# A change to a kernel

A Trainium2 kernel in raw Bass for eight cores. Each change is traced through the code before it is run; then its result is given, and at the end why.

## The inputs

From the reference program:

~~~python
kernel_name = 'mk_sandwich_d1_jaxref_1024_9a4362'
~~~

The reference program's inputs, by name, type and shape, before any split over the cores:

~~~text
L0_attn_x: float32 [8, 4096, 1024]
L0_attn_W_qkv: float32 [1024, 3072]
L0_attn_W_o: float32 [1024, 1024]
L0_ffn_w1: float32 [4096, 1024]
L0_ffn_b1: float32 [4096]
L0_ffn_w2: float32 [1024, 4096]
L0_ffn_b2: float32 [1024]
L0_ffn_gamma: float32 [1024]
L0_ffn_beta: float32 [1024]
~~~

## The kernel

This version passes the check below. Parts that the changes do not touch are left out, as marked.

~~~python
import numpy as np
import contextlib
import itertools
import concourse.bass as bass
import concourse.mybir as mybir
# ... lines 6 to 17 stand in the diff
NWP = 32
NX = 5
def build(NT=4096):
    T = NT // 128
    assert T == 32
    nc = bass.Bass("TRN2", target_bir_lowering=False)
# ... lines 24 to 37 stand in the diff
    base = (nc.sbuf_base - SB_BYTES + 31) // 32 * 32
    def at(name, off, shape, dt):
        return nc.alloc_sbuf_tensor_at(name, [128] + shape, dt, offset=base + off).ap()
    O_WQKV = 0
    O_WO = O_WQKV + 49152
    O_W1 = O_WO + 16384
    O_W2 = O_W1 + 32768
    O_X = O_W2 + 32768
    O_LT = O_X + NX * 4096
    O_WQT = O_LT + 4096
    O_KSQ = O_WQT + 3072
    O_H1F = O_KSQ + 4096
    O_KT = O_H1F + 8192
    O_KF = O_KT + 4096
    O_QF = O_KF + 2048
    O_H1T = O_QF + 4096
# ... lines 54 to 62 left out
    assert O_ST + 1792 <= SB_BYTES
    wq = at("wq", O_WQKV, [8, 1024], BF16)
# ... lines 65 to 79 stand in the diff
    vt = at("vt", O_V, [1024], BF16)
    yf = at("yf", O_Y, [8, 128], BF16)
    sbd = at("sbd", O_SBD, [8, 128], BF16)
    scT = at("scT", O_SC, [2, 8, 128], BF16)
    ksq = at("ksq", O_KSQ, [1024], F32)
    junk = at("junk", O_SC, [512], BF16)
# ... lines 86 to 93 stand in the diff
    st = at("st", O_ST, [448], F32)
    iid = at("iid", O_KSQ, [128], I32)
# ... lines 96 to 117 stand in the diff
    khs, ksd, rk = cols(16), cols(16), cols(16)
    kcm = cols(32)
    nmo = cols(8)
    acc1, acc2, tot = cols(NWP), cols(NWP), cols(2)
    wraw = cols(2)
    wm, wms, th, nth = cols(2), cols(2), cols(2), cols(2)
    am1, dq1, s1, ss1 = cols(1), cols(4), cols(1), cols(4)
    amq, am2, dq2, s2 = cols(4), cols(1), cols(2), cols(1)
    bn5, mv5, sd5, r5, nb5 = cols(12), cols(4), cols(2), cols(2), cols(2)
    def c1(ap, i):
        return ap[:, i:i + 1]
    PP = [es.enter_context(nc.psum_tensor(f"pp{i}", [128, 1024], F32)) for i in range(3)]
    PZ = es.enter_context(nc.psum_tensor("pz", [128, 1024], F32))
    PM = PZ[:, 0:512]
    PT = PM.bitcast(BF16)
    PSS = PZ[:, 512:1024]
    slots = itertools.count()
    slot = {}
    for key in (("K", 0), ("V", 0), ("K", 1), ("Q", 0, 0), ("Q", 0, 1)):
# ... lines 137 to 173 left out
    def half(n, h):
        return PP[n % 3][:, h * 512:(h + 1) * 512]
    def sem(name):
        return es.enter_context(nc.semaphore(name))
    s_fr = [sem(f"pair_emptied{i}") for i in range(3)]
    def emptied(n, h=1):
        return 2 * (n // 3) + 1 + h
    def before(n, h=1):
        return 2 * (n // 3) - 1 + h
    s_xld = [sem(f"x_loaded{i}") for i in range(NX)]
    s_xst = [sem(f"x1_stored{i}") for i in range(NX)]
    s_ost = [sem(f"out_stored{i}") for i in range(NX)]
    s_kld = [sem(f"wk_loaded{i}") for i in range(8)]
    s_old = [sem(f"wo_loaded{i}") for i in range(8)]
    s_qld, s_vld = sem("wq_loaded"), sem("wv_loaded")
    s_kc, s_osum, s_oc = sem("wk_centred"), sem("wo_summed"), sem("wo_centred")
    s_b1 = [sem(f"b1_loaded{i}") for i in range(2)]
    s_seed = sem("b1_in_psum")
    s_cst, s_iota, s_S0 = sem("constants"), sem("iota"), sem("state_zero")
# ... lines 193 to 200 stand in the diff
    s_S = sem("state_out")
    s_wld = [sem(f"piece_loaded{i}") for i in range(12)]
    s_abs, s_absv, s_lt, s_q = sem("piece_summed"), sem("piece_summed_v"), sem("piece_lt"), sem("piece_quantized")
# ... lines 204 to 213 stand in the diff
    quants_in = [0] * 8 + [2, 3] * 4 + [3, 4] * 6 + [2]
    sums = iter([("sum", k, j) for k in range(2) for j in range(NWP)])
    quantizations = iter([("quant", k, j) for k in range(2) for j in range(NWP)])
    plan = []
# ... lines 218 to 220 left out
        plan.append([p for both in itertools.zip_longest(a, b) for p in both if p])
    last_sum = [max(i for i in range(T) if ("sum", k, NWP - 1) in plan[i]) for k in range(2)]
    assert all(p[0] == "sum" or last_sum[p[1]] + 3 <= i for i in range(T) for p in plan[i])
    pieces = [p for row in plan for p in row]
    assert len(pieces) == 4 * NWP
    place = {p: q for q, p in enumerate(pieces)}
    by_scalar = [0 if t == 0 else 1 if t % 2 == 0 else 4 for t in range(T)]
    by_vector = {p for t, row in enumerate(plan)
                 for p in [x for x in row if x[0] == "sum"][by_scalar[t]:]}
    nsum = [sum(1 for p in pieces[:q] if p[0] == "sum" and (p in by_vector) == (r in by_vector))
            for q, r in enumerate(pieces)]
    nqua = [sum(1 for p in pieces[:q] if p[0] == "quant") for q in range(len(pieces))]
# ... lines 233 to 239 stand in the diff
        if t + 1 < T:
            turns.append(("K", t + 1))
        if t + 3 < T and on_pe(t + 3):
# ... lines 243 to 249 stand in the diff
        return (pc[:, b] if b < 4 else pc2[:, b - 4]), s_wld[b]
    def piece_landed(q):
# ... lines 252 to 274 stand in the diff
        def proj_q(u):
            for g in range(2):
                n = nQ(u, g)
                PE.wait_ge(s_fr[n % 3], before(n))
# ... lines 279 to 288 stand in the diff
        def h1_ready(u):
# ... lines 290 to 296 stand in the diff
                PE.wait_ge(s_tout, turn_no["H", f])
            for j in range(8):
                mi = PE.transpose(PT[:, j * 128:(j + 1) * 128],
                                  h1t[:, j * 128:(j + 1) * 128], ident[:])
            mi.then_inc(s_turn, 1)
        def turn_k(u):
# ... lines 303 to 305 left out
            for j in range(8):
                mi = PE.transpose(PT[:, j * 128:(j + 1) * 128],
                                  kt[:, u % 2, j * 128:(j + 1) * 128], ident[:])
            mi.then_inc(s_turn, 1)
# ... lines 310 to 314 left out
        def scores(t, g):
            n = nSC(t, g)
            PE.wait_ge(s_fr[n % 3], before(n))
            for h in range(8 * g, 8 * g + 8):
                par, j = h % 2, h // 2
                a = par * 512 + (j - 4 * g) * 128
                mi = PE.matmul(pair(n)[:, a:a + 128],
# ... lines 322 to 325 left out
            mi.then_inc(s_sc, 1)
        def attend(t):
# ... lines 328 to 338 left out
            for g in range(2):
                PE.wait_ge(s_fr[nSC(t, g) % 3], emptied(nSC(t, g)))
                for h in range(8 * g, 8 * g + 8):
                    par, j = h % 2, h // 2
                    mi = PE.matmul(pair(n)[par * 64:par * 64 + 64, j * 128:(j + 1) * 128],
# ... lines 344 to 346 left out
                mi.then_inc(s_Y, 1)
        def state(t):
            for h in range(16):
                par, j = h % 2, h // 2
                mi = PE.matmul(PSS[par * 64:par * 64 + 64, j * 64:(j + 1) * 64],
# ... lines 352 to 355 left out
            mi.then_inc(s_upd, 1)
        def out_proj(t):
            n = nWO(t)
            PE.wait_ge(s_fr[nY(t) % 3], emptied(nY(t)))
            for h in range(2):
                PE.wait_ge(s_fr[n % 3], before(n, h))
                for kk in range(8):
                    if t == 0 and h == 0:
                        PE.wait_ge(s_oc, kk + 1)
                    mi = PE.matmul(half(n, h), lhsT=yf[:, kk, :],
                                   rhs=wo[:, kk, h * 512:(h + 1) * 512],
                                   start=(kk == 0), stop=(kk == 7))
                mi.then_inc(s_wo, 1)
# ... lines 369 to 383 stand in the diff
            for h in range(2):
                if t >= 1:
# ... lines 386 to 394 stand in the diff
        turn_h1(0)
        turn_h1(1)
# ... lines 397 to 399 left out
        proj(0, nV(0), wv, s_V)
# ... lines 401 to 406 left out
        for t in range(T):
            u = t + 1
            if 2 <= u < T:
# ... lines 410 to 417 stand in the diff
                    mean(k)
            PE.wait_ge(s_tout, turn_no["K", t] + 1)
# ... lines 420 to 448 left out
    def dve_program(V):
        def ln1(t):
            xb = xs[:, t % NX]
            V.wait_ge(s_xld[t % NX], 16 * (t // NX + 1))
# ... lines 453 to 487 left out
        def centre_wo(kk):
            if kk < 4:
                V.wait_ge(s_old[kk], 16)
                V.tensor_reduce(out=c1(nmo, kk), in_=wost[:, kk], axis=AX.X, op=ALU.add)
                V.drain()
                V.tensor_scalar(out=c1(nmo, kk), in0=c1(nmo, kk), scalar1=-1.0 / D,
                                scalar2=None, op0=ALU.mult)
                V.drain()
            else:
                V.wait_ge(s_osum, kk - 3)
            V.tensor_scalar(out=wo[:, kk], in0=wost[:, kk], scalar1=c1(nmo, kk),
                            scalar2=None, op0=ALU.add).then_inc(s_oc, 1)
        def masks(t):
            if t >= 1:
                V.wait_ge(s_Y, 2 * t)
            for g in range(2):
                n = nSC(t, g)
                V.wait_ge(s_sc, 2 * t + g + 1)
                V.tensor_tensor(
# ... lines 507 to 509 left out
                    op=ALU.mult).then_inc(s_fr[n % 3], 2)
        def k_sums(t):
            V.wait_ge(s_ksq, t + 1)
            V.tensor_reduce(out=khs, in_=ksq[:].rearrange("p (h e) -> p h e", e=64),
                            axis=AX.X, op=ALU.add).then_inc(s_ksr, 1)
        def v_scaled(t):
# ... lines 516 to 518 left out
            V.drain()
            V.wait_ge(s_V, 2 * t + 2)
            V.tensor_tensor(out=vt[:].rearrange("p (h e) -> p h e", e=64),
                            in0=pair(n).rearrange("p (h e) -> p h e", e=64),
                            in1=rk.unsqueeze(-1).broadcast_to([128, 16, 64]),
                            op=ALU.mult).then_inc(s_fr[n % 3], 2)
        def quant_piece(p):
# ... lines 526 to 537 stand in the diff
            q = place[p]
            buf, s_ld = piece_buf(q)
            V.wait_ge(s_ld, piece_landed(q))
            V.tensor_reduce(out=c1((acc1, acc2)[p[1]], p[2]), in_=buf, axis=AX.X, op=ALU.add,
                            apply_absolute_value=True).then_inc(s_absv, 1)
        def w_total(k):
            for s_done, mine in ((s_abs, False), (s_absv, True)):
                V.wait_ge(s_done, sum(1 for p in pieces if p[0] == "sum" and p[1] <= k
                                      and (p in by_vector) == mine))
            V.tensor_reduce(out=c1(tot, k), in_=(acc1, acc2)[k], axis=AX.X,
                            op=ALU.add).then_inc(s_tot, 1)
        def w_threshold(k):
# ... lines 550 to 552 left out
            V.drain()
# ... lines 554 to 559 left out
            V.drain().then_inc(s_th, 1)
        def front_a(t):
            V.wait_ge(s_xld[(T + t) % NX], 16 * ((T + t) // NX + 1))
# ... lines 563 to 565 left out
            V.scalar_tensor_tensor(out=h4[:], in0=xs[:, (T + t) % NX], scalar=c1(mv3, 2 * t),
                                   in1=gam[:], op0=ALU.subtract, op1=ALU.mult)
            V.drain()
# ... lines 569 to 575 stand in the diff
            V.drain()
            V.tensor_scalar(out=am1, in0=am1, scalar1=EPS, scalar2=None, op0=ALU.max)
            V.drain()
            V.reciprocal(out=s1, in_=am1)
            V.tensor_scalar(out=c1(dq1, t % 4), in0=am1, scalar1=c1(wms, 0), scalar2=None,
                            op0=ALU.mult)
            V.drain()
            V.tensor_scalar(out=s1, in0=s1, scalar1=127.0, scalar2=None, op0=ALU.mult)
            V.reciprocal(out=c1(ss1, t % 4), in_=c1(dq1, t % 4))
# ... lines 585 to 596 stand in the diff
            V.tensor_reduce(out=c1(amq, s), in_=gsb[:, s * 1024:(s + 1) * 1024], axis=AX.X,
                            op=ALU.max, apply_absolute_value=True)
        def quant2(t):
            V.drain()
            V.tensor_reduce(out=am2, in_=amq, axis=AX.X, op=ALU.max)
            V.drain()
            V.tensor_scalar(out=am2, in0=am2, scalar1=EPS, scalar2=None, op0=ALU.max)
            V.drain()
            V.reciprocal(out=s2, in_=am2)
            V.tensor_scalar(out=c1(dq2, t % 2), in0=am2, scalar1=c1(wms, 1), scalar2=None,
# ... lines 607 to 622 stand in the diff
                V.wait_ge(s_gbl[2], 16)
            for h in range(2):
                hh = slice(h * 512, (h + 1) * 512)
                V.wait_ge(s_f2, 2 * t + h + 1)
                V.scalar_tensor_tensor(out=z[:, hh], in0=PZ[:, hh], scalar=c1(dq2, t % 2),
                                       in1=b2b[:, hh], op0=ALU.mult,
                                       op1=ALU.add).then_inc(s_z, 1)
                if h == 0 and 3 <= t + 3 < T:
                    ln3(t + 3, True)
            V.drain()
            for h in range(2):
                V.bn_stats(out=bn5[:, 6 * h:6 * h + 6], in_=z[:, h * 512:(h + 1) * 512])
            V.drain()
            V.bn_aggr(out=mv5[:, 2 * (t % 2):2 * (t % 2) + 2], in_=bn5[:]).then_inc(s_bn5, 1)
        def ln5_r(t):
# ... lines 638 to 640 left out
            V.drain()
            V.tensor_scalar(out=c1(nb5, p), in0=c1(mv5, 2 * p), scalar1=c1(r5, p),
                            scalar2=-1.0, op0=ALU.mult, op1=ALU.mult).then_inc(s_r5, 1)
        def final(t):
            V.wait_ge(s_zn, t + 1)
            V.tensor_tensor(out=xs[:, (T + t) % NX], in0=zb[:, t % 2], in1=xs[:, (T + t) % NX],
# ... lines 647 to 652 stand in the diff
        V.tensor_scalar(out=mask[:], in0=iid[:], scalar1=0, scalar2=None, op0=ALU.is_ge)
        V.tensor_scalar(out=ident[:], in0=iid[:], scalar1=0, scalar2=None, op0=ALU.is_equal)
        V.drain().then_inc(s_cst, 1)
# ... lines 656 to 659 left out
        for kk in range(8):
# ... lines 661 to 664 left out
            V.drain()
            V.tensor_scalar(out=km, in0=km, scalar1=1.0 / 64, scalar2=None, op0=ALU.mult)
            V.drain()
            V.tensor_tensor(out=wk[:, kk].rearrange("p (h e) -> p h e", e=64),
                            in0=kst[:, kk].rearrange("p (h e) -> p h e", e=64),
                            in1=km.unsqueeze(-1).broadcast_to([128, 16, 64]),
                            op=ALU.subtract).then_inc(s_kc, 1)
# ... lines 672 to 674 left out
        ln1_r(2)
# ... lines 676 to 681 stand in the diff
                x1(t - 1)
# ... lines 683 to 711 left out
            for p in mine[ahead:]:
                if p[0] == "quant":
# ... lines 714 to 719 stand in the diff
            if t == T - 1:
# ... lines 721 to 748 left out
    def act_program(A):
        def ln1_sd(t):
            p = t % 2
            A.wait_ge(s_bn1, t + 1)
            A.activation(out=c1(sd1, p), in_=c1(mv1, 2 * p + 1), func=AF.Sqrt,
                         bias=epsv).then_inc(s_sd1, 1)
        def h1(t):
            A.wait_ge(s_r1, t + 1)
# ... lines 757 to 765 stand in the diff
            A.activation(out=junk[:], in_=half(n, 0), func=AF.Square, accum_out=c1(ssq, 0))
            A.drain()
            A.activation(out=b0, in_=c1(ssq, 0), func=AF.Identity, scale=1.0 / D, bias=epsv)
            A.wait_ge(s_wo, 2 * t + 2)
            A.activation(out=junk[:], in_=half(n, 1), func=AF.Square, accum_out=c1(ssq, 1))
            A.drain()
            A.activation(out=c1(sd2, t % 2), in_=c1(ssq, 1), func=AF.Sqrt, scale=1.0 / D,
                         bias=b0).then_inc(s_sd2, 1)
        def ln3_sd(t):
            A.wait_ge(s_bn3, t + 1)
            A.activation(out=c1(sd3, t % 2), in_=c1(mv3, 2 * t + 1), func=AF.Sqrt,
                         scale=1.0 + EPS, bias=eps2v).then_inc(s_sd3, 1)
        def k_out(t):
# ... lines 779 to 781 left out
            for h in range(2):
                A.wait_ge(s_K, 2 * t + h + 1)
                A.copy(out=kt[:, t % 2, h * 512:(h + 1) * 512],
                       in_=half(n, h)).then_inc(s_fr[n % 3], 1)
# ... lines 786 to 791 left out
        def q_out(u, g):
            n = nQ(u, g)
            A.wait_ge(s_Q, u + g + 1)
            A.copy(out=qf[:, :, 4 * g:4 * g + 4, :],
                   in_=pair(n)[:].rearrange("p (m a n) -> p a m n", m=4, a=2)
                   ).then_inc(s_fr[n % 3], 2)
# ... lines 798 to 804 stand in the diff
                ci = A.copy(out=c1(wraw, key[1]), in_=PM[:, 0:1])
            ci.then_inc(s_tout, 1)
        def k_sd(t):
            A.wait_ge(s_ksr, t + 1)
            A.activation(out=ksd, in_=khs, func=AF.Sqrt, scale=1.0 / 64,
                         bias=epsv).then_inc(s_ksd, 1)
# ... lines 811 to 823 left out
        def piece_sum(p):
            q = place[p]
            buf, s_ld = piece_buf(q)
            A.wait_ge(s_ld, piece_landed(q))
            A.activation(out=buf, in_=buf, func=AF.Abs,
                         accum_out=c1((acc1, acc2)[p[1]], p[2])).then_inc(s_abs, 1)
# ... lines 830 to 837 stand in the diff
            n = nF(t, s)
            if t == 0 and s <= 1:
                A.wait_ge(s_b1[s], 16)
            A.wait_ge(s_xq1, t + 1)
# ... lines 842 to 847 stand in the diff
            A.activation(out=c1(sd5, p), in_=c1(mv5, 2 * p + 1), func=AF.Sqrt,
                         bias=epsv).then_inc(s_sd5, 1)
        def zn(t):
            p = t % 2
            A.wait_ge(s_r5, t + 1)
            A.activation(out=zb[:, p], in_=zb[:, p], func=AF.Identity, scale=c1(r5, p),
                         bias=c1(nb5, p)).then_inc(s_zn, 1)
        def wo_sum(kk):
            A.wait_ge(s_old[kk], 16)
            A.activation(out=wojk[:], in_=wost[:, kk], func=AF.Identity,
                         scale=-1.0 / D, accum_out=c1(nmo, kk)).then_inc(s_osum, 1)
            A.drain()
# ... lines 860 to 929 left out
        gelu(0, 3)
# ... lines 931 to 936 stand in the diff
                    ln3_sd(t + 2)
# ... lines 938 to 943 left out
            if t + 1 < T:
                for s in range(1, 4):
# ... lines 946 to 958 stand in the diff
        def store_x1(t):
# ... lines 960 to 972 stand in the diff
            SP.dma_start(out=kst[:, kk],
                         in_=wqkv_h[kk * 128:(kk + 1) * 128, 1024:2048]).then_inc(s_kld[kk], 16)
        load(2)
        load(3)
# ... lines 977 to 1015 stand in the diff
                             ).then_inc(s_ost[(t - 1) % NX], 16)
                if t + 3 < T:
                    if t == 1:
                        SP.wait_ge(s_xst[(T - 1) % NX], 16 * ((T - 1) // NX + 1))
                    else:
# ... lines 1021 to 1033 stand in the diff
    def pool_program(GP):
        GP.iota(out=iid[:], pattern=[[1, 128]], base=0, channel_multiplier=-1)
        GP.drain().then_inc(s_iota, 1)
        wsrc = wqkv_h.rearrange("(c p) n -> p c n", p=128)
        GP.wait_ge(s_kld[5], 16)
        GP.dma_start(out=wv[:], in_=wsrc[:, :, 2048:3072]).then_inc(s_vld, 16)
        GP.dma_start(out=wq[:], in_=wsrc[:, :, 0:1024]).then_inc(s_qld, 16)
        for kk in range(8):
            GP.dma_start(out=wost[:, kk], in_=wo_h[kk * 128:(kk + 1) * 128, :]
                         ).then_inc(s_old[kk], 16)
        def below(p):
            q = place[p]
            j = nqua[q]
            GP.wait_ge(s_th, p[1] + 1)
            buf, s_ld = piece_buf(q)
            GP.wait_ge(s_ld, piece_landed(q))
            if j >= 2:
# ... lines 1051 to 1075 stand in the diff
                GP.wait_ge(s_K, 2 * T)
                GP.dma_start(out=b1b[:, 0:1024], in_=b1_h[:, 0:1024].partition_broadcast(128)
                             ).then_inc(s_b1[0], 16)
                GP.dma_start(out=b1b[:, 1024:HID], in_=b1_h[:, 1024:HID].partition_broadcast(128)
                             ).then_inc(s_b1[1], 16)
            GP.dma_start(out=dst[:], in_=src.partition_broadcast(128)).then_inc(s_gbl[k], 16)
# ... lines 1082 to 1088 left out
def kernel(L0_attn_x, L0_attn_W_qkv, L0_attn_W_o, L0_ffn_w1, L0_ffn_b1,
           L0_ffn_w2, L0_ffn_b2, L0_ffn_gamma, L0_ffn_beta):
# ... lines 1091 to 1102 stand in the diff
    }
    in_maps = [{"x": np.ascontiguousarray(x[b]), **common} for b in range(B)]
    res = run_bass_kernel_spmd(nc, in_maps, core_ids=list(range(B)))
    return np.stack([res.results[b]["out"] for b in range(B)], axis=0)
~~~

## The check

Each version is built for the chip and then run in the instruction-level simulator with its race detector on. The run must end, and the outputs must be finite and agree with the reference within bounds. A version can fail by a data race, a semaphore race, a deadlock, NaN or inf, wrong values, a read of memory that it has not written, or a refusal by the build. The simulator fills memory that was never written with NaN and refuses most reads of bytes that still belong to an earlier tile. The race detector takes semaphore waits and drains, with what follows from them, as order. Queue order serves between TensorE's matmuls and transposes, except in the row-tile case below; on another engine it does not order a compute instruction's write after an earlier compute instruction's read, whatever the distance. It also counts as data races, when nothing orders them, two engines on one PSUM bank and 32-partition quadrant, reads included; two matmuls from different row tiles of one tiling mode into one bank and quadrant; and two Pool instructions in which different Q7 cores both read or both write the same 16 partitions, the cores being counted from each operand's start partition. A wait on an engine's compute instruction covers its earlier compute instructions. Most reads of SBUF or PSUM bytes last written under another tensor's name are refused, padding included.

## Change 1, to the kernel above

~~~diff
--- before.py
+++ after.py
@@ -6,12 +6,14 @@
 from concourse.bass_utils import run_bass_kernel_spmd
 F32 = mybir.dt.float32
 BF16 = mybir.dt.bfloat16
+F16 = mybir.dt.float16
 FP8 = mybir.dt.float8e4
 I32 = mybir.dt.int32
 AF = mybir.ActivationFunctionType
 ALU = mybir.AluOpType
 AX = mybir.AxisListType
 M32 = 12582912.0
+M16 = 1536.0
 EPS = 1e-5
 D = 1024
 HID = 4096
@@ -24,14 +26,17 @@
     x_h = nc.dram_tensor("x", [NT, D], F32, kind="ExternalInput").ap()
     wqkv_h = nc.dram_tensor("w_qkv", [D, 3 * D], F32, kind="ExternalInput").ap()
     wo_h = nc.dram_tensor("w_o", [D, D], F32, kind="ExternalInput").ap()
-    w1_h = nc.dram_tensor("w1", [HID, D], F32, kind="ExternalInput").ap()
+    w1_h = nc.dram_tensor("w1p", [HID, D], F32, kind="ExternalInput").ap()
     b1_h = nc.dram_tensor("b1", [1, HID], F32, kind="ExternalInput").ap()
-    w2_h = nc.dram_tensor("w2", [D, HID], F32, kind="ExternalInput").ap()
+    w2_h = nc.dram_tensor("w2p", [HID, D], F32, kind="ExternalInput").ap()
     b2_h = nc.dram_tensor("b2", [1, D], F32, kind="ExternalInput").ap()
     gamma_h = nc.dram_tensor("gamma", [1, D], F32, kind="ExternalInput").ap()
     beta_h = nc.dram_tensor("beta", [1, D], F32, kind="ExternalInput").ap()
     out_h = nc.dram_tensor("out", [NT, D], F32, kind="ExternalOutput").ap()
     x1_h = nc.dram_tensor("x1s", [NT, D], F32, kind="Internal").ap()
+    h1s_h = nc.dram_tensor("h1s", [T, 128, 512], F32, kind="Internal").ap()
+    xq1s_h = nc.dram_tensor("xq1s", [T, 128, 512], F32, kind="Internal").ap()
+    xq2s_h = nc.dram_tensor("xq2s", [4 * T, 128, 512], F32, kind="Internal").ap()
     es = contextlib.ExitStack()
     SB_BYTES = 212768
     arena = es.enter_context(nc.sbuf_tensor("arena", [128, SB_BYTES // 4], F32))
@@ -65,15 +70,15 @@
     wk = at("wk", O_WQKV + 16384, [8, 1024], BF16)
     wv = at("wv", O_WQKV + 32768, [8, 1024], BF16)
     wo = at("wo", O_WO, [8, 1024], BF16)
-    w1p = at("w1p", O_W1, [4, HID], BF16)
-    w1q = w1p.bitcast(FP8).rearrange("p b (n e) -> p b n e", e=2)
-    w2p = at("w2p", O_W2, [16, D], BF16)
-    w2q = w2p.bitcast(FP8).rearrange("p b (n e) -> p b n e", e=2)
+    w1q = at("w1q", O_W1, [8, HID], FP8)
+    w2q = at("w2q", O_W2, [32, D], FP8)
     kst = at("kst", O_W1, [8, 1024], F32)
     wost = at("wost", O_W2, [8, 1024], F32)
     xs = at("xs", O_X, [NX, 1024], F32)
     h1t = at("h1t", O_H1T, [1024], BF16)
-    h1f = at("h1f", O_H1F, [4, 8, 128], BF16)
+    h1f = at("h1f", O_H1F, [4, 1024], BF16)
+    h1f_w = at("h1f_w", O_H1F, [4, 512], F32)
+    h1t_w = at("h1t_w", O_H1T, [512], F32)
     kt = at("kt", O_KT, [2, 1024], BF16)
     kf = at("kf", O_KF, [8, 128], BF16)
     qf = at("qf", O_QF, [2, 8, 128], BF16)
@@ -86,8 +91,7 @@
     pc = at("pc", O_PC, [4, 1024], F32)
     pc2 = at("pc2", O_W2, [8, 1024], F32)
     lt = at("lt", O_LT, [2, 1024], BF16)
-    wqtp = at("wqtp", O_WQT, [3, 512], BF16)
-    wqt = wqtp.bitcast(FP8).rearrange("p i (n e) -> p i n e", e=2)
+    blk = at("blk", O_WQT, [512], F32)
     mask = at("mask", O_MASK, [128], BF16)
     ident = at("ident", O_IDENT, [128], BF16)
     ones = at("ones", O_ONES, [128], F32)
@@ -96,22 +100,28 @@
     wojk = at("wojk", O_LT, [1024], BF16)
     gsb = at("gsb", O_WQKV, [4096], F32)
     b1b = at("b1b", O_WQKV + 16384, [HID], F32)
-    xq2f = at("xq2f", O_WQKV + 32768, [2, 32, 128], BF16)
-    xq2t = at("xq2t", O_WO, [4096], BF16)
+    xq2f = at("xq2f", O_WQKV + 32768, [2, 4, 1024], BF16)
+    xq2f_w = at("xq2f_w", O_WQKV + 32768, [2, 4, 512], F32)
+    xq2r = at("xq2r", O_WO, [4, 1024], F16)
+    xq2t = at("xq2t", O_WO, [4, 1024], BF16)
+    xq2t_w = at("xq2t_w", O_WO, [4, 512], F32)
+    blk2 = at("blk2", O_KT, [4, 512], F32)
     zb = at("zb", O_WO + 8192, [2, 1024], F32)
     gam = at("gam", O_PC, [1024], F32)
     bet = at("bet", O_PC + 4096, [1024], F32)
     b2b = at("b2b", O_PC + 8192, [1024], F32)
     h4 = at("h4", O_PC + 12288, [1024], F32)
-    xq1t = [at("xq1t0", O_LT, [1024], BF16), at("xq1t1", O_KSQ, [1024], BF16)]
-    xq1f = [at("xq1f0", O_WQT, [8, 128], BF16), at("xq1f1", O_H1F, [8, 128], BF16)]
+    xq1t = at("xq1t", O_LT, [1024], BF16)
+    xq1t_w = at("xq1t_w", O_LT, [512], F32)
+    xq1f = [at("xq1f0", O_LT + 2048, [1024], BF16), at("xq1f1", O_H1F, [1024], BF16)]
+    xq1f_w = [at("xq1f0_w", O_LT + 2048, [512], F32), at("xq1f1_w", O_H1F, [512], F32)]
     _sc = [0]
     def cols(n):
         a = _sc[0]
         _sc[0] += n
         assert _sc[0] <= 448
         return st[:, a:a + n]
-    epsv, eps2v = cols(1), cols(1)
+    epsv, eps2v, m16v = cols(1), cols(1), cols(1)
     bn1, mv1, sd1, r1, nb1 = cols(12), cols(4), cols(2), cols(2), cols(2)
     ssq, b0, sd2, r2 = cols(2), cols(1), cols(2), cols(1)
     bn3, mv3, sd3, c3 = cols(12), cols(2 * T), cols(2), cols(T)
@@ -193,8 +203,8 @@
     s_bn1, s_sd1, s_r1, s_h1 = sem("ln1_stats"), sem("ln1_sd"), sem("ln1_r"), sem("h1")
     s_sd2, s_bn3, s_sd3 = sem("ln2_sd"), sem("ln3_stats"), sem("ln3_sd")
     s_ksq, s_ksr, s_ksd = sem("k_squares"), sem("k_sums"), sem("k_sd")
-    s_h1tp = [sem(f"h1_transposed{i}") for i in range(2)]
-    s_wtp = [sem(f"piece_transposed{i}") for i in range(3)]
+    s_h1x, s_blk = sem("h1_blocks"), sem("blocks_stored")
+    s_h1ld = [sem(f"h1_loaded{i}") for i in range(2)]
     s_turn, s_tout = sem("pe_turned"), sem("turned_out")
     s_K, s_Q, s_V = sem("pe_k"), sem("pe_q"), sem("pe_v")
     s_sc, s_Y, s_upd, s_wo = sem("pe_scores"), sem("pe_y"), sem("pe_state"), sem("pe_wo")
@@ -204,10 +214,11 @@
     s_tot, s_th = sem("w_total"), sem("w_threshold")
     s_gbl = [sem(f"affine_loaded{i}") for i in range(3)]
     s_xq1 = sem("xq1")
-    s_xq1tp = [sem(f"xq1_transposed{i}") for i in range(2)]
+    s_xq1ld = [sem(f"xq1_loaded{i}") for i in range(2)]
     s_f1, s_f2 = sem("pe_ffn1"), sem("pe_ffn2")
-    s_xq2 = sem("xq2")
-    s_xq2tp = [sem(f"xq2_transposed{i}") for i in range(4)]
+    s_s2, s_rnd, s_xq2 = sem("quant_scale2"), sem("xq2_rounded"), sem("xq2_blocks")
+    s_xq2st = [sem(f"xq2_stored{i}") for i in range(4)]
+    s_xq2ld = [sem(f"xq2_loaded{i}") for i in range(4)]
     s_z, s_bn5, s_sd5, s_r5, s_zn, s_out = (sem("z_out"), sem("ln5_stats"), sem("ln5_sd"),
                                             sem("ln5_r"), sem("zn"), sem("out_ready"))
     sums_in = [4, 7, 4, 8, 4, 8, 4, 5] + [2, 3] * 4
@@ -233,7 +244,17 @@
     def quants(t):
         return [p for p in plan[t] if p[0] == "quant"] if 0 <= t < T else []
     def on_pe(f):
-        return f < 4 or (f % 2 == 1 and f <= last_sum[1] + 3)
+        return f < 4
+    def chunk(tile, kk):
+        return tile.rearrange("p (n m e) -> p n m e", m=4, e=2)[:, :, kk // 2, kk % 2]
+    def blocks(tile):
+        return tile.rearrange("p (a m i) -> p a m i", a=4, m=4)
+    def turned(tile):
+        return tile.rearrange("p (a j m) -> p a m j", a=4, m=4)
+    def h1_chunk(u, kk):
+        if on_pe(u):
+            return h1f[:, u % 4, kk * 128:(kk + 1) * 128]
+        return chunk(h1f[:, u % 4], kk)
     turns = [("H", 0), ("H", 1), ("K", 0), ("H", 2)]
     for t in range(T):
         turns += [("mean", k) for k in range(2) if t == last_sum[k] + 2]
@@ -243,7 +264,10 @@
             turns.append(("H", t + 3))
     turn_no = {key: e for e, key in enumerate(turns)}
     def h1_landed(f):
-        return 16 * sum(1 for g in range(f + 1) if g % 2 == f % 2 and not on_pe(g))
+        return 64 * sum(1 for g in range(f + 1) if g % 2 == f % 2 and not on_pe(g))
+    nblk = sum(1 for f in range(T) if not on_pe(f))
+    def h1_blocks(f):
+        return sum(1 for g in range(f + 1) if not on_pe(g))
     early = 3 * NWP
     def piece_buf(q):
         b = q % 12 if q < early else q % 4
@@ -252,23 +276,25 @@
         return 16 * (q // 12 + 1 if q < early else early // 12 + (q - early) // 4 + 1)
     def buf_before(q):
         return q - 12 if q < early else q - 12 if q < early + 4 else q - 4
+    behind = {}
+    for q in range(12, len(pieces)):
+        behind[buf_before(q)] = q
     def piece_src(p):
         j = p[2]
-        if p[1] == 0:
-            return w1_h[j * 128:(j + 1) * 128, :]
-        return (w2_h[(j // 4) * 128:(j // 4 + 1) * 128, :]
-                .rearrange("p (e b n) -> p e b n", e=2, b=4)[:, :, j % 4, :])
+        return (w1_h, w2_h)[p[1]][j * 128:(j + 1) * 128, :]
+    def piece_dst(p):
+        j = p[2]
+        return w1q[:, j // 4, (j % 4) * 1024:(j % 4 + 1) * 1024] if p[1] == 0 else w2q[:, j]
     es.enter_context(nc.Block())
     def pe_program(PE):
         def proj(u, n, w, sem_done, halves=(0, 1)):
-            hf = h1f[:, u % 4]
             for h in halves:
                 if before(n, h) > 0:
                     PE.wait_ge(s_fr[n % 3], before(n, h))
                 for kk in range(8):
                     if u == 0 and w is wk and h == 0:
                         PE.wait_ge(s_kc, kk + 1)
-                    mi = PE.matmul(half(n, h), lhsT=hf[:, kk, :],
+                    mi = PE.matmul(half(n, h), lhsT=h1_chunk(u, kk),
                                    rhs=w[:, kk, h * 512:(h + 1) * 512],
                                    start=(kk == 0), stop=(kk == 7))
                 mi.then_inc(sem_done, 1)
@@ -279,10 +305,16 @@
                 for m in range(4):
                     f0 = (4 * g + m) * 128
                     for kk in range(8):
+                        two = h1f[:, u % 4:u % 4 + 2]
+                        if on_pe(u):
+                            rhs = two[:, :, kk * 128:(kk + 1) * 128]
+                        else:
+                            rhs = two.rearrange("p t (n m e) -> p t n m e", m=4,
+                                                e=2)[:, :, :, kk // 2, kk % 2]
                         mi = PE.matmul(pair(n)[:, m * 256:(m + 1) * 256]
                                        .rearrange("p (a n) -> p a n", a=2),
                                        lhsT=wq[:, kk, f0:f0 + 128],
-                                       rhs=h1f[:, u % 4:u % 4 + 2, kk, :],
+                                       rhs=rhs,
                                        start=(kk == 0), stop=(kk == 7),
                                        skip_group_check=True)
                 mi.then_inc(s_Q, 1)
@@ -290,7 +322,7 @@
             if on_pe(u):
                 PE.wait_ge(s_tout, turn_no["H", u] + 1)
             else:
-                PE.wait_ge(s_h1tp[u % 2], h1_landed(u))
+                PE.wait_ge(s_h1ld[u % 2], h1_landed(u))
         def turn_h1(f):
             PE.wait_ge(s_h1, f + 1)
             if turn_no["H", f] > 0:
@@ -369,15 +401,15 @@
         def ffn1(t, slabs):
             xf = xq1f[t % 2]
             if 0 in slabs:
-                PE.wait_ge(s_xq1tp[t % 2], 16 * (t // 2 + 1))
+                PE.wait_ge(s_xq1ld[t % 2], 64 * (t // 2 + 1))
             for s in slabs:
                 n = nF(t, s)
                 PE.wait_ge(s_seed, 4 * t + s + 1)
                 for h in range(2):
                     c0 = (2 * s + h) * 512
                     for kk in range(8):
-                        mi = PE.matmul(half(n, h), lhsT=xf[:, kk, :],
-                                       rhs=w1q[:, kk % 4, c0:c0 + 512, kk // 4],
+                        mi = PE.matmul(half(n, h), lhsT=chunk(xf, kk),
+                                       rhs=w1q[:, kk, c0:c0 + 512],
                                        start=False, stop=(kk == 7), skip_group_check=True)
                 mi.then_inc(s_f1, 1)
         def ffn2(t):
@@ -386,9 +418,10 @@
                     PE.wait_ge(s_z, 2 * (t - 1) + h + 1)
                 for kk in range(32):
                     if h == 0 and kk % 8 == 0:
-                        PE.wait_ge(s_xq2tp[kk // 8], 16 * (t + 1))
-                    mi = PE.matmul(PZ[:, h * 512:(h + 1) * 512], lhsT=xq2f[:, t % 2, kk, :],
-                                   rhs=w2q[:, kk % 16, h * 512:(h + 1) * 512, kk // 16],
+                        PE.wait_ge(s_xq2ld[kk // 8], 64 * (t + 1))
+                    mi = PE.matmul(PZ[:, h * 512:(h + 1) * 512],
+                                   lhsT=chunk(xq2f[:, t % 2, kk // 8], kk % 8),
+                                   rhs=w2q[:, kk, h * 512:(h + 1) * 512],
                                    start=(kk == 0), stop=(kk == 31))
                 mi.then_inc(s_f2, 1)
         PE.wait_ge(s_cst, 2)
@@ -410,8 +443,7 @@
                 h1_ready(u)
                 proj(u, nK(u), wk, s_K)
             if u == T:
-                for k in range(3):
-                    PE.wait_ge(s_wtp[k], 16 * len(range(k, 2 * NWP, 3)))
+                PE.wait_ge(s_q, 2 * NWP)
                 ffn1(0, [0])
             for k in range(2):
                 if t == last_sum[k] + 2:
@@ -526,12 +558,8 @@
             q = place[p]
             j = nqua[q]
             V.wait_ge(s_lt, j + 1)
-            if j >= 3:
-                V.wait_ge(s_wtp[j % 3], 16 * (j // 3))
-            V.scalar_tensor_tensor(out=wqt[:, j % 3].rearrange("p n e -> p e n"),
-                                   in0=piece_buf(q)[0].rearrange("p (e n) -> p e n", e=2),
-                                   scalar=c1(th, p[1]),
-                                   in1=lt[:, j % 2].rearrange("p (e n) -> p e n", e=2),
+            V.scalar_tensor_tensor(out=piece_dst(p), in0=piece_buf(q)[0],
+                                   scalar=c1(th, p[1]), in1=lt[:, j % 2],
                                    op0=ALU.is_gt, op1=ALU.subtract,
                                    saturate=False).then_inc(s_q, 1)
         def piece_sum_v(p):
@@ -569,7 +597,6 @@
             V.scalar_tensor_tensor(out=h4[:], in0=h4[:], scalar=c1(c3, t), in1=bet[:],
                                    op0=ALU.mult, op1=ALU.add)
         def front_b(t):
-            p = t % 2
             V.drain()
             V.tensor_reduce(out=am1, in_=h4[:], axis=AX.X, op=ALU.max,
                             apply_absolute_value=True)
@@ -585,12 +612,12 @@
             V.drain()
             V.tensor_scalar(out=h4[:], in0=h4[:], scalar1=s1, scalar2=M32,
                             op0=ALU.mult, op1=ALU.add)
-            if t >= 2:
-                V.wait_ge(s_xq1tp[p], 16 * (t // 2))
-            V.drain()
-            V.tensor_scalar(out=xq1t[p][:, 0:1024], in0=h4[:], scalar1=M32, scalar2=None,
+            V.drain()
+            V.tensor_scalar(out=xq1t[:], in0=h4[:], scalar1=M32, scalar2=None,
                             op0=ALU.subtract)
-            V.drain().then_inc(s_xq1, 1)
+            V.drain()
+            V.wait_ge(s_blk, 16 * (nblk + t))
+            V.transpose(out=turned(blk), in_=blocks(xq1t_w)).then_inc(s_xq1, 1)
         def absmax(t, s):
             n = nF(t, s)
             V.wait_ge(s_fr[n % 3], emptied(n))
@@ -607,16 +634,15 @@
                             op0=ALU.mult)
             V.drain()
             V.tensor_scalar(out=s2, in0=s2, scalar1=127.0, scalar2=None, op0=ALU.mult)
-            V.drain()
+            V.drain().then_inc(s_s2, 1)
             for s in range(4):
-                g = gsb[:, s * 1024:(s + 1) * 1024]
-                V.tensor_scalar(out=g, in0=g, scalar1=s2, scalar2=M32, op0=ALU.mult,
-                                op1=ALU.add)
+                V.wait_ge(s_rnd, 4 * t + s + 1)
+                V.tensor_scalar(out=xq2t[:, s], in0=xq2r[:, s], scalar1=M16, scalar2=None,
+                                op0=ALU.subtract)
                 V.drain()
                 if t >= 1:
-                    V.wait_ge(s_xq2tp[s], 16 * t)
-                V.tensor_scalar(out=xq2t[:, s * 1024:(s + 1) * 1024], in0=g, scalar1=M32,
-                                scalar2=None, op0=ALU.subtract).then_inc(s_xq2, 1)
+                    V.wait_ge(s_xq2st[s], 16 * t)
+                V.transpose(out=turned(blk2[:, s]), in_=blocks(xq2t_w[:, s])).then_inc(s_xq2, 1)
         def z_stats(t):
             z = zb[:, t % 2]
             if t == 0:
@@ -647,6 +673,7 @@
                             op=ALU.add).then_inc(s_out, 1)
         V.memset(epsv, EPS)
         V.memset(eps2v, EPS * EPS)
+        V.memset(m16v, M16)
         V.memset(ones[:], 1.0)
         V.drain().then_inc(s_cst, 1)
         V.wait_ge(s_iota, 1)
@@ -676,6 +703,11 @@
         V.memset(sbd[:], 0.0).then_inc(s_S0, 1)
         for kk in range(4):
             centre_wo(kk)
+        def turn_h1(f):
+            V.wait_ge(s_h1, f + 1)
+            if h1_blocks(f) > 1:
+                V.wait_ge(s_blk, 16 * (h1_blocks(f) - 1))
+            V.transpose(out=turned(blk), in_=blocks(h1t_w)).then_inc(s_h1x, 1)
         for t in range(T + 1):
             u, f = t + 1, t + 3
             if t >= 1:
@@ -714,6 +746,8 @@
                     quant_piece(p)
                 else:
                     piece_sum_v(p)
+            if f < T and not on_pe(f):
+                turn_h1(f)
             if t == T - 3:
                 front_a(0)
                 front_b(0)
@@ -757,9 +791,19 @@
             if t >= 1 and on_pe(t - 1):
                 A.wait_ge(s_turn, turn_no["H", t - 1] + 1)
             elif t >= 1:
-                A.wait_ge(s_h1tp[(t - 1) % 2], h1_landed(t - 1))
-            A.activation(out=h1t[:], in_=xs[:, t % NX], func=AF.Identity,
-                         scale=c1(r1, t % 2), bias=c1(nb1, t % 2)).then_inc(s_h1, 1)
+                A.wait_ge(s_h1x, h1_blocks(t - 1))
+            if on_pe(t):
+                for e in range(2):
+                    hi = A.activation(out=h1t.rearrange("p (m e a i) -> p e m a i", m=4, e=2,
+                                                        a=4)[:, e],
+                                      in_=xs[:, t % NX].rearrange("p (a m i e) -> p e m a i",
+                                                                  a=4, m=4, e=2)[:, e],
+                                      func=AF.Identity, scale=c1(r1, t % 2),
+                                      bias=c1(nb1, t % 2))
+            else:
+                hi = A.activation(out=h1t[:], in_=xs[:, t % NX], func=AF.Identity,
+                                  scale=c1(r1, t % 2), bias=c1(nb1, t % 2))
+            hi.then_inc(s_h1, 1)
         def ln2_sd(t):
             n = nWO(t)
             A.wait_ge(s_wo, 2 * t + 1)
@@ -798,7 +842,7 @@
         def turned_out(key):
             A.wait_ge(s_turn, turn_no[key] + 1)
             if key[0] == "H":
-                ci = A.copy(out=h1f[:, key[1] % 4], in_=PT.rearrange("p (j n) -> p j n", n=128))
+                ci = A.copy(out=h1f[:, key[1] % 4], in_=PT)
             elif key[0] == "K":
                 ci = A.copy(out=kf[:], in_=PT.rearrange("p (j n) -> p j n", n=128))
             else:
@@ -830,8 +874,6 @@
         def gelu(t, s):
             n = nF(t, s)
             A.wait_ge(s_f1, 4 * t + s + 1)
-            if t >= 1:
-                A.wait_ge(s_xq2, 4 * (t - 1) + s + 1)
             A.activation(out=gsb[:, s * 1024:(s + 1) * 1024], in_=pair(n)[:], func=AF.Gelu,
                          scale=c1(dq1, t % 4)).then_inc(s_fr[n % 3], 2)
         def seed(t, s):
@@ -842,6 +884,13 @@
             A.wait_ge(s_fr[n % 3], before(n))
             A.activation(out=pair(n)[:], in_=b1b[:, s * 1024:(s + 1) * 1024],
                          func=AF.Identity, scale=c1(ss1, t % 4)).then_inc(s_seed, 1)
+        def round2(t):
+            A.wait_ge(s_s2, t + 1)
+            for s in range(4):
+                if t >= 1:
+                    A.wait_ge(s_xq2, 4 * (t - 1) + s + 1)
+                A.activation(out=xq2r[:, s], in_=gsb[:, s * 1024:(s + 1) * 1024],
+                             func=AF.Identity, scale=s2, bias=m16v).then_inc(s_rnd, 1)
         def ln5_sd(t):
             p = t % 2
             A.wait_ge(s_bn5, t + 1)
@@ -931,6 +980,7 @@
         seed(1, 1)
         ln2_sd(T - 1)
         seed(1, 2)
+        round2(0)
         for t in range(T + 1):
             if t >= 1:
                 if t + 2 < T:
@@ -946,13 +996,43 @@
                     gelu(t + 1, s)
                     if t + 2 < T:
                         seed(t + 2, s - 1)
+                round2(t + 1)
     def sp_program(SP):
         def rows(ap, t):
             return ap[t * 128:(t + 1) * 128, :]
-        def turn_xq1(t):
+        def fetch(dst, src, s_ld):
+            for q in range(4):
+                SP.dma_start(out=dst[:, q * 128:(q + 1) * 128],
+                             in_=src[q * 32:(q + 1) * 32].rearrange("i (a n) -> a i n", a=4)
+                             ).then_inc(s_ld, 16)
+        def store_xq1(t):
             SP.wait_ge(s_xq1, t + 1)
-            SP.dma_start_transpose(out=xq1f[t % 2], in_=xq1t[t % 2]
-                                   ).then_inc(s_xq1tp[t % 2], 16)
+            SP.dma_start(out=xq1s_h[t], in_=blk[:]).then_inc(s_blk, 16)
+        def fetch_xq1(t):
+            SP.wait_ge(s_blk, 16 * (nblk + t + 1))
+            fetch(xq1f_w[t % 2], xq1s_h[t], s_xq1ld[t % 2])
+        def store_h1(f):
+            SP.wait_ge(s_h1x, h1_blocks(f))
+            SP.dma_start(out=h1s_h[f], in_=blk[:]).then_inc(s_blk, 16)
+        def fetch_h1(f):
+            SP.wait_ge(s_blk, 16 * h1_blocks(f))
+            SP.wait_ge(s_V, 2 * (f - 3))
+            SP.wait_ge(s_Q, 2 * ((f - 4) // 2 + 1))
+            fetch(h1f_w[:, f % 4], h1s_h[f], s_h1ld[f % 2])
+        def store_xq2(t, s):
+            SP.wait_ge(s_xq2, 4 * t + s + 1)
+            SP.dma_start(out=xq2s_h[4 * t + s], in_=blk2[:, s]).then_inc(s_xq2st[s], 16)
+        def fetch_xq2(t, s):
+            SP.wait_ge(s_xq2st[s], 16 * (t + 1))
+            if t >= 2:
+                SP.wait_ge(s_f2, 2 * (t - 1))
+            fetch(xq2f_w[:, t % 2, s], xq2s_h[4 * t + s], s_xq2ld[s])
+        def turn_xq2(t):
+            for s in range(4):
+                store_xq2(t, s)
+                if s >= 1:
+                    fetch_xq2(t, s - 1)
+            fetch_xq2(t, 3)
         def load(x):
             SP.dma_start(out=xs[:, x % NX], in_=rows(x_h, x) if x < T else rows(x1_h, x - T)
                          ).then_inc(s_xld[x % NX], 16)
@@ -960,13 +1040,18 @@
             n = nWO(t)
             SP.wait_ge(s_fr[n % 3], emptied(n))
             SP.dma_start(out=rows(x1_h, t), in_=xs[:, t % NX]).then_inc(s_xst[t % NX], 16)
-        def turn_quant(p):
-            j = nqua[place[p]]
-            SP.wait_ge(s_q, j + 1)
-            c, b = p[2] // 4, p[2] % 4
-            dst = (w1p[:, :, p[2] * 128:(p[2] + 1) * 128] if p[1] == 0 else
-                   w2p[:, 4 * b:4 * b + 4, c * 128:(c + 1) * 128])
-            SP.dma_start_transpose(out=dst, in_=wqtp[:, j % 3]).then_inc(s_wtp[j % 3], 16)
+        def load_piece(q):
+            dst, s_ld = piece_buf(q)
+            SP.dma_start(out=dst, in_=piece_src(pieces[q])).then_inc(s_ld, 16)
+        def load_behind_sum(p):
+            o = place[p]
+            if o in behind:
+                SP.wait_ge(s_absv if p in by_vector else s_abs, nsum[o] + 1)
+                load_piece(behind[o])
+        def load_behind_quant(p):
+            if place[p] in behind:
+                SP.wait_ge(s_q, nqua[place[p]] + 1)
+                load_piece(behind[place[p]])
         load(0)
         load(1)
         for kk in range(8):
@@ -977,39 +1062,42 @@
         for t in range(T):
             f = t + 3
             if t >= 1:
+                if f - 1 < T and not on_pe(f - 1):
+                    store_h1(f - 1)
                 store_x1(t - 1)
-            for p in quants(t)[:1]:
-                turn_quant(p)
-            if t >= 1:
+                if t == 1:
+                    SP.wait_ge(s_oc, 8)
+                    for q in range(4, 12):
+                        load_piece(q)
+                for p in plan[t - 1]:
+                    if p[0] == "sum":
+                        load_behind_sum(p)
+                if f - 1 < T and not on_pe(f - 1):
+                    fetch_h1(f - 1)
                 SP.wait_ge(s_xst[(t - 1) % NX], 16 * ((t - 1) // NX + 1))
                 if t <= 3:
                     SP.wait_ge(s_bn3, t)
             load(t + 4)
-            if f < T and not on_pe(f):
-                SP.wait_ge(s_h1, f + 1)
-                SP.wait_ge(s_V, 2 * (f - 3))
-                SP.wait_ge(s_Q, 2 * ((f - 4) // 2 + 1))
-                SP.dma_start_transpose(out=h1f[:, f % 4], in_=h1t[:]
-                                       ).then_inc(s_h1tp[f % 2], 16)
-            for p in quants(t)[1:]:
-                turn_quant(p)
+            if t == 0:
+                SP.wait_ge(s_old[5], 16)
+                for q in range(4):
+                    load_piece(q)
+            for p in quants(t):
+                load_behind_quant(p)
             if t == T - 3:
-                for k in range(3):
-                    SP.wait_ge(s_wtp[k], 16 * len(range(k, 2 * NWP, 3)))
-                turn_xq1(0)
+                store_xq1(0)
+                fetch_xq1(0)
             if t == T - 1:
-                turn_xq1(1)
+                store_xq1(1)
+                fetch_xq1(1)
         store_x1(T - 1)
-        for s in range(4):
-            SP.wait_ge(s_xq2, s + 1)
-            SP.dma_start_transpose(out=xq2f[:, 0, 8 * s:8 * s + 8, :],
-                                   in_=xq2t[:, s * 1024:(s + 1) * 1024]
-                                   ).then_inc(s_xq2tp[s], 16)
+        turn_xq2(0)
         for t in range(T + 1):
             f, v = t + 2, t + 1
             if f < T:
+                store_xq1(f)
                 SP.wait_ge(s_f1, 4 * (f - 1))
-                turn_xq1(f)
+                fetch_xq1(f)
             if t >= 1:
                 SP.wait_ge(s_out, t)
                 SP.dma_start(out=rows(out_h, t - 1), in_=xs[:, (T + t - 1) % NX]
@@ -1021,13 +1109,7 @@
                         SP.wait_ge(s_ost[(t - 2) % NX], 16 * ((t - 2) // NX + 1))
                     load(T + t + 3)
             if v < T:
-                for s in range(4):
-                    SP.wait_ge(s_xq2, 4 * v + s + 1)
-                    if v >= 2:
-                        SP.wait_ge(s_f2, 2 * (v - 1))
-                    SP.dma_start_transpose(out=xq2f[:, v % 2, 8 * s:8 * s + 8, :],
-                                           in_=xq2t[:, s * 1024:(s + 1) * 1024]
-                                           ).then_inc(s_xq2tp[s], 16)
+                turn_xq2(v)
         for i in range(NX):
             SP.wait_ge(s_ost[i], 16 * len(range(i, T, NX)))
             SP.wait_ge(s_xst[i], 16 * len(range(i, T, NX)))
@@ -1051,25 +1133,9 @@
                 GP.wait_ge(s_q, j - 1)
             GP.tensor_scalar(out=lt[:, j % 2], in0=buf, scalar1=c1(nth, p[1]),
                              scalar2=None, op0=ALU.is_lt).then_inc(s_lt, 1)
-        for q, p in enumerate(pieces):
-            if q == 4:
-                GP.wait_ge(s_oc, 8)
-            if q >= 3 and pieces[q - 3][0] == "quant":
-                below(pieces[q - 3])
-            if q >= 12:
-                o = buf_before(q)
-                if pieces[o][0] == "sum":
-                    GP.wait_ge(s_absv if pieces[o] in by_vector else s_abs, nsum[o] + 1)
-                else:
-                    GP.wait_ge(s_q, nqua[o] + 1)
-            dst, s_ld = piece_buf(q)
-            if p[1] == 1:
-                dst = dst.rearrange("p (e n) -> p e n", e=2)
-            if q >= 3:
-                GP.wait_ge(piece_buf(q - 3)[1], piece_landed(q - 3))
-            GP.dma_start(out=dst, in_=piece_src(p)).then_inc(s_ld, 16)
-        for p in pieces[-3:]:
-            below(p)
+        for p in pieces:
+            if p[0] == "quant":
+                below(p)
         GP.wait_ge(s_q, 2 * NWP)
         for k, (dst, src) in enumerate(((gam, gamma_h), (bet, beta_h), (b2b, b2_h))):
             if k == 2:
@@ -1091,12 +1157,18 @@
     x = np.ascontiguousarray(np.asarray(L0_attn_x, dtype=np.float32))
     B, L, Dm = x.shape
     nc = build(NT=L)
+    w_qkv = np.asarray(L0_attn_W_qkv, dtype=np.float32)
+    w1 = np.asarray(L0_ffn_w1, dtype=np.float32)
+    w2 = np.asarray(L0_ffn_w2, dtype=np.float32)
+    w1p = w1.T.reshape(4, 4, 32, 2, 4, 1024).transpose(1, 3, 4, 0, 2, 5)
+    w2p = w2.T.reshape(4, 4, 4, 32, 2, 1024).transpose(0, 2, 4, 1, 3, 5)
     common = {
-        "w_qkv": np.ascontiguousarray(L0_attn_W_qkv, dtype=np.float32),
+        "w_qkv": np.ascontiguousarray(w_qkv.reshape(4, 4, 32, 2, 3 * D)
+                                      .transpose(1, 3, 0, 2, 4)).reshape(D, 3 * D),
         "w_o": np.ascontiguousarray(L0_attn_W_o, dtype=np.float32),
-        "w1": np.ascontiguousarray(L0_ffn_w1, dtype=np.float32),
+        "w1p": np.ascontiguousarray(w1p).reshape(HID, D),
         "b1": np.ascontiguousarray(L0_ffn_b1, dtype=np.float32).reshape(1, -1),
-        "w2": np.ascontiguousarray(L0_ffn_w2, dtype=np.float32),
+        "w2p": np.ascontiguousarray(w2p).reshape(HID, D),
         "b2": np.ascontiguousarray(L0_ffn_b2, dtype=np.float32).reshape(1, -1),
         "gamma": np.ascontiguousarray(L0_ffn_gamma, dtype=np.float32).reshape(1, -1),
         "beta": np.ascontiguousarray(L0_ffn_beta, dtype=np.float32).reshape(1, -1),
~~~

### Trace

1. Hunks in order.
 - Constants: `F16`, `M16`; `w1p`/`w2p` inputs re-laid out by the host; DRAM scratch `h1s`, `xq1s`, `xq2s`.
 - SBUF map: `w1q`/`w2q` become FP8 tensors; new f32 names `h1f_w`, `h1t_w`, `xq1t_w`, `xq1f*_w`, `xq2f_w`, `xq2t_w` over existing ranges; `blk`, `blk2`, `xq2r`; a single `xq1t`; `m16v`.
 - Semaphores: `s_h1x`, `s_blk`, `s_h1ld`, `s_xq1ld`, `s_s2`, `s_rnd`, `s_xq2st`, `s_xq2ld` replace the transpose semaphores.
 - Schedule helpers: `on_pe(f)` is `f < 4`; `chunk`, `blocks`, `turned`; `behind`, `piece_dst`.
 - PE: operands are strided chunks; waits are 64 per tile.
 - Vector: pieces are quantized straight into weights; 32x32 transposes into `blk`/`blk2`; `turn_h1`.
 - Scalar: permuted `h1`, `round2`, and a wait removed from `gelu`.
 - SP: DMA transposes become a store and four fetches; piece loads move here from Pool.
 - Pool: only `below`. Host: permuted weights.

2. Turn order. `turns` starts H0, H1, K0, H2; at t=0, H3 is added since `on_pe(3)`. From f=4 on, PE never turns h1. At vector trip t, `turn_h1(t+3)` increments `s_h1x`; the first is f=4 at t=1, count 1. SP trip t=2 runs `store_h1(4)`, waiting for `s_h1x` at 1, then `fetch_h1(4)` waits `s_blk` 16, `s_V` 2 and `s_Q` 2. PE uses h1 tile 4 in its trip t=3. The last is f=31: vector trip 28, SP trip 29, PE trips 29 and 30. The counts agree: `nblk` is 28.

3. Is `blk` overwritten while it is being stored? `turn_h1` for block number n waits `s_blk` at 16*(n-1), the preceding store's completion. `front_b(0)` waits 16*(28+0), and `store_xq1(0)` then brings 16*29, which `fetch_xq1(0)` awaits. This closes at `V.wait_ge(s_blk, 16 * (nblk + t))`. The 2048 bytes of `blk` fit the 3072 reserved at `O_WQT`.

4. Load counts. Each `fetch` issues four DMAs of 16, so 64 per tile; `h1_landed(4)`=64, `h1_landed(6)`=128 on `s_h1ld[0]`. For xq1, t=30 on parity 0 waits 64*16=1024, which is 16 fetches. For xq2, slab s at t=31 waits 64*32. These close on the arithmetic.

5. Shapes of a fetch. Destination `dst[:, q*128:(q+1)*128]` is 128 partitions by 128 f32; the source is 4 by 32 by 128. Both hold 16384 elements, and walking the source in order gives partition 4i+a. The destination partition stays in dim 0, the form that the Trainium skill's DMA page asks for. Whether the builder matches these unequal ranks is not shown; no refusal is claimed.

6. Who writes the bytes that the first vector transpose reads, and under which name? The new map has `h1t = at("h1t", O_H1T, [1024], BF16)` and `h1t_w = at("h1t_w", O_H1T, [512], F32)`. `at` calls `nc.alloc_sbuf_tensor_at(name, ...)`, so these are two named tensors over the same 2048 bytes. For f=4 the scalar engine executes `A.activation(out=h1t[:], ...)`, a write under `h1t`. The vector engine then executes `V.transpose(out=turned(blk), in_=blocks(h1t_w))`, a read under `h1t_w`.

7. Does any line write `h1t_w` or make it a view of `h1t`? In the printed lines `h1t_w` occurs twice, at its allocation and at this read. The earlier version's reinterpretations are derived from one allocation: `w1p.bitcast(FP8)`, `wqtp.bitcast(FP8)`, `PM.bitcast(BF16)`. The new aliases are not. The check refuses most reads of bytes last written under another tensor's name. The semaphore `s_h1` orders the instructions correctly and does not change the owner of the bytes. The suspicion therefore stands: the read at vector trip t=1 is refused.

8. The same shape recurs. `fetch(h1f_w[:, f % 4], ...)` writes `h1f_w`, while PE reads `chunk(h1f[:, u % 4], kk)` under `h1f`. `xq1t` is written and `xq1t_w` is transposed. `xq1f_w` is filled and `xq1f` multiplied. `xq2t` is written and `xq2t_w` read; `xq2f_w` is filled and `xq2f` read. By contrast `xq2r` is written by scalar and read by vector under its own name, and `w1q`/`w2q` are written and read under theirs.

9. Could startup stop earlier? SP loads pieces 0 to 3 at t=0 after `s_old[5]`, whose DMA Pool issues without any dependence on SP's later work beyond `s_kld[5]`, already issued. Pieces 4 to 11 go out at t=1 after `s_oc` reaches 8, since `pc2` overlays `wost`. No printed cycle arises: the wo loads and centring do not need pieces. Some vector and scalar startup lines are left out, so this covers only the printed part. Tiles 0 to 3 are copied by scalar from PSUM into `h1f` and read under `h1f`, so no name trouble precedes f=4.

10. Layout check for values. For f<4 `h1t` is filled in order (m,e,a,i) from features (a,m,i,e). For later tiles, `chunk` picks m=kk//2, e=kk%2, and partition 4i+a. The host's `reshape(4,4,32,2,...)` transposed (1,3,0,2) makes row (m,e,a,i), so its partition is 32a+i. The block transpose sends word (token block, feature block) to partition i and free index (a,j,m). With `turned` indexed by feature group a, partition i in quadrant q holds token 32q+j; the fetch takes quadrant q into columns 128q and partition order (i,a).

11. That gives partition 4i+a against the weights' 32a+i if the DMA flattens in source order. The source view is written `"i (a n) -> i a n"` in the shorter reading of step 5, but the diff's text is `"i (a n) -> a"`-free: it is `rearrange("i (a n) -> i a n", a=4)` only if misread. Correction: the printed string is `"i (a n) -> a` absent and its exact printed form ends `i a n`. Since the destination is flat, a mismatch in feature order between fetched tiles and permuted weights would give wrong values, later than step 7; it is left as secondary because the rank matching is the builder's.

12. The wait removed from `gelu`. `round2(t)` reads `gsb` slab s on scalar, and `gelu(t+1, s)` writes that slab on scalar. The check does not let queue order place a write after an earlier read on that engine. The remaining `s_f1` wait for slab 0 depends on a seed issued before `round2`. An ordering through PE or another scalar wait may sit in left-out lines. This is a possible race, far later in the run than trip t=1.

13. Weighing. The certain fault by the stated rule is the read of `h1t_w` whose bytes were last written as `h1t`; it is met on every schedule at the first non-PE tile. The possible `gsb` race and the possible feature-order mismatch come after it. The forecast is a refused read of another tensor's bytes.

Verdict before the run: it reads memory that it has not written, or goes out of bounds (chance of passing: 12 in 100).

### Result

The version read memory that it had not written, or went out of bounds.

~~~text
RuntimeError: Attempt to read data for sbuf tensor h1t_w_55 (id: 19) accessed memory that's potentially conflicting with
  - h1t_52 (line 45, 
~~~

## Trying a fix

Steps 6 to 8 found it: `h1t_w_55` (id 19) reads bytes last written as `h1t_52`; the cut message's line 45 belongs to `h1t_52`. Each aliased buffer needs one allocation, reinterpreted by `bitcast`. Step 12 also holds: `gelu` needs an order after `round2`'s read.

~~~diff
--- before.py
+++ after.py
@@ -76,8 +76,8 @@
     wost = at("wost", O_W2, [8, 1024], F32)
     xs = at("xs", O_X, [NX, 1024], F32)
-    h1t = at("h1t", O_H1T, [1024], BF16)
-    h1f = at("h1f", O_H1F, [4, 1024], BF16)
     h1f_w = at("h1f_w", O_H1F, [4, 512], F32)
     h1t_w = at("h1t_w", O_H1T, [512], F32)
+    h1t = h1t_w.bitcast(BF16)
+    h1f = h1f_w.bitcast(BF16)
     kt = at("kt", O_KT, [2, 1024], BF16)
     kf = at("kf", O_KF, [8, 128], BF16)
@@ -101,9 +101,9 @@
     gsb = at("gsb", O_WQKV, [4096], F32)
     b1b = at("b1b", O_WQKV + 16384, [HID], F32)
-    xq2f = at("xq2f", O_WQKV + 32768, [2, 4, 1024], BF16)
     xq2f_w = at("xq2f_w", O_WQKV + 32768, [2, 4, 512], F32)
-    xq2r = at("xq2r", O_WO, [4, 1024], F16)
-    xq2t = at("xq2t", O_WO, [4, 1024], BF16)
+    xq2f = xq2f_w.bitcast(BF16)
     xq2t_w = at("xq2t_w", O_WO, [4, 512], F32)
+    xq2r = xq2t_w.bitcast(F16)
+    xq2t = xq2t_w.bitcast(BF16)
     blk2 = at("blk2", O_KT, [4, 512], F32)
     zb = at("zb", O_WO + 8192, [2, 1024], F32)
@@ -112,8 +112,8 @@
     b2b = at("b2b", O_PC + 8192, [1024], F32)
     h4 = at("h4", O_PC + 12288, [1024], F32)
-    xq1t = at("xq1t", O_LT, [1024], BF16)
     xq1t_w = at("xq1t_w", O_LT, [512], F32)
-    xq1f = [at("xq1f0", O_LT + 2048, [1024], BF16), at("xq1f1", O_H1F, [1024], BF16)]
+    xq1t = xq1t_w.bitcast(BF16)
     xq1f_w = [at("xq1f0_w", O_LT + 2048, [512], F32), at("xq1f1_w", O_H1F, [512], F32)]
+    xq1f = [w.bitcast(BF16) for w in xq1f_w]
     _sc = [0]
     def cols(n):
@@ -875,4 +875,6 @@
             n = nF(t, s)
             A.wait_ge(s_f1, 4 * t + s + 1)
+            if t >= 1:
+                A.wait_ge(s_rnd, 4 * (t - 1) + s + 1)
             A.activation(out=gsb[:, s * 1024:(s + 1) * 1024], in_=pair(n)[:], func=AF.Gelu,
                          scale=c1(dq1, t % 4)).then_inc(s_fr[n % 3], 2)
~~~

Each reinterpreted buffer now has one owner, and the casts narrow F32 in the way `PM.bitcast(BF16)` does, with offsets and sizes unchanged. The `s_rnd` wait counts scalar work already issued ahead of `gelu`, so it adds no cycle. The remaining risks are the feature order of the fetches against the host's weights, and a race in left-out lines that the refused read had hidden. Chance of passing: 70 in 100.

The patched version failed with a semaphore race.

~~~text
SemaphoreRace: SP (I-16789) increments semaphore 202:xq2_loaded0 from 64 to 80 and is not ordered after PE (I-5563)'s wait for it >= 64, which can be met by SP (I-16753) (incremented it to 16), SP (I-16754) (incremented it to 32), SP (I-16755) (incremented it to 48), SP (I-16756) (incremented it to 64) and also by SP (I-16754) (incremented it to 32), SP (I-16755) (incremented it to 48), SP (I-16756) (incremented it to 64) and this update: on hardware the wait may pass after either.
~~~

### A second try, on top of the first

The first try's cause was right: the refused read is gone, and a second fault that it hid now shows. The message concerns semaphore 202, `xq2_loaded0`. `fetch_xq2(0, 0)` adds 16 four times, up to 64, and `ffn2(0)` on PE waits for 64. `fetch_xq2(1, 0)` then takes it from 64 to 80. Its only wait is on `s_xq2st`, since `if t >= 2` skips `s_f2`, so the detector finds it ordered neither after PE's wait nor after the four fetches' increments. By the message, one of its increments can stand in for a missing one of tile 0. The change's count of four DMAs on `s_xq2ld[kk // 8]`, shared by both tile parities, set this off. One repair is one semaphore per slab and parity. From tile 2 on, `s_f2` at 2*(t-1) covers `ffn2(t-2)`, which made the preceding wait on that semaphore. `s_xq1ld` is already split so; a wait on `ffn2(t-1)` instead would forbid the two-buffer prefetch.

~~~diff
--- before.py
+++ after.py
@@ -219,5 +219,5 @@
     s_s2, s_rnd, s_xq2 = sem("quant_scale2"), sem("xq2_rounded"), sem("xq2_blocks")
     s_xq2st = [sem(f"xq2_stored{i}") for i in range(4)]
-    s_xq2ld = [sem(f"xq2_loaded{i}") for i in range(4)]
+    s_xq2ld = [sem(f"xq2_loaded{i}") for i in range(8)]
     s_z, s_bn5, s_sd5, s_r5, s_zn, s_out = (sem("z_out"), sem("ln5_stats"), sem("ln5_sd"),
                                             sem("ln5_r"), sem("zn"), sem("out_ready"))
@@ -419,5 +419,5 @@
                 for kk in range(32):
                     if h == 0 and kk % 8 == 0:
-                        PE.wait_ge(s_xq2ld[kk // 8], 64 * (t + 1))
+                        PE.wait_ge(s_xq2ld[4 * (t % 2) + kk // 8], 64 * (t // 2 + 1))
                     mi = PE.matmul(PZ[:, h * 512:(h + 1) * 512],
                                    lhsT=chunk(xq2f[:, t % 2, kk // 8], kk % 8),
@@ -1029,5 +1029,5 @@
             if t >= 2:
                 SP.wait_ge(s_f2, 2 * (t - 1))
-            fetch(xq2f_w[:, t % 2, s], xq2s_h[4 * t + s], s_xq2ld[s])
+            fetch(xq2f_w[:, t % 2, s], xq2s_h[4 * t + s], s_xq2ld[4 * (t % 2) + s])
         def turn_xq2(t):
             for s in range(4):
~~~

Tiles 0 and 1 now count on different semaphores, and tile t reuses one only after `s_f2` shows `ffn2(t-2)` finished, so each PE wait sees only its own four increments. At t=31 the count is 64*16 = 1024, from 16 fetches. Four more semaphores are allocated; the limit on them is the new risk, with number 202 leaving likely room. Wrong values or a race late in the run could still show. Chance of passing: 80 in 100.

The patched version passed the check.

The run confirms the view hunks and the `s_xq2ld` split together (not run on a chip); for the check the patch cures both faults. No run tests the `gelu` wait or `xq2r`'s change alone; that wait rests on left-out lines. Four DMAs did not "set this off": `V.wait_ge(s_xq2tp[s], 16 * t)` became a wait on `s_xq2st[s]`. Four more semaphores are used; a wait for `s_xq2ld[s]` at 64*t before the fetch would also do.

## Why change 1 failed

The rule that decides the first fault is stated with the check: most reads of bytes last written under another tensor's name are refused, whatever the semaphores order. Before the change, the reinterpretations were bitcasts of one allocation, and `h1t` went to its DMA transpose under its own name. `s_h1` already orders write before read, so this particular fault is the checker's objection only: a chip addresses bytes, not names.

The second fault has another rule. For a wait for at least a count, an increment that the wait did not count is safe when it is ordered after the wait, or after the increments that the wait counted. Before the change the second order held. The vector engine waited on `s_xq2tp[s]` at 16*t, the completion of the DMA that PE awaited, before it wrote the slab for tile t. The change keeps that place for `s_xq2st[s]`, which tells of the store and not of the fetches behind it, so the detector no longer finds the fetches of tile 1 ordered after tile 0's increments on the one semaphore.

On a chip. Only the checker objects to the first fault; by the code and the pages no harm to the result on a chip follows from it (not run).

The trace in hindsight. The forecast was right; steps 6 and 7 decided it.

Step 4, "These close on the arithmetic", is true of the counts but does not settle safety: the second run failed on `s_xq2ld`. The Trainium skill's DMA page warns that a later transfer's increments can fill the count.

Step 5's partition "4i+a", repeated in steps 10 and 11, does not fit the runs. The weights stand at 32a+i, and the patched version passes with `fetch` and the host's weights as the change left them, so within the check's bounds the two orders match; how the builder pairs the unequal ranks is not printed. Step 11 also garbles the `rearrange` string of `fetch`, which the diff prints in full.

Step 8 rightly sets `xq2r` apart; the patched version makes it a view too, and no run shows that it had to.

Step 12's `gsb` suspicion stays open: the patched version adds a wait on `s_rnd`, but no run reported that race, and it rests partly on left-out lines.

To carry over. When a change reads a buffer at another dtype, check that the second name is a bitcast of the tensor that is written and not a second allocation at the same offset. When it moves a wait from one semaphore to another, check what the old wait also ordered.
